# Expert-phase start-up moved under the attention loop: SBUF stage layout, first slot tile and weight loads, kfill fill, table-driven x loads

A Trainium2 kernel in raw Bass, reviewed for correctness before it was run.

## The reference

~~~python
import numpy as np
import jax
import jax.numpy as jnp
def _softmax(x, axis=-1):
    return jax.nn.softmax(x, axis=axis)
def _gelu(x):
    return jax.nn.gelu(x, approximate=True)
def _silu(x):
    return jax.nn.silu(x)
def _sigmoid(x):
    return jax.nn.sigmoid(x)
def _layernorm(x, axis=-1, eps=1e-05):
    m = jnp.mean(x, axis=axis, keepdims=True)
    v = jnp.var(x, axis=axis, keepdims=True)
    return (x - m) / jnp.sqrt(v + eps)
def _scatter_add(tgt, idx, src, axis=0):
    return tgt.at[idx].add(src)
def _segment_sum(src, seg, n):
    return jax.ops.segment_sum(src, seg, n)
kernel_name = 'mk_prb_d1_jaxref_r4_b0a03f'
def setup_inputs(seed: int=0):
    np.random.seed(seed)
    _w = jnp.asarray
    def _L0_attn_setup():
        import jax, jax.numpy as jnp
        import numpy as np
        DIM = 256
        HEADS = 16
        HEAD_DIM = DIM // HEADS
        def _xavier(key, shape):
            fan_out, fan_in = shape
            limit = float(np.sqrt(6.0 / (fan_in + fan_out)))
            return jax.random.uniform(key, shape, jnp.float32, -limit, limit)
        key = jax.random.key(seed)
        kx, kv, kk, kq = jax.random.split(key, 4)
        x = jax.random.normal(kx, (4, 512, DIM), jnp.float32)
        Wv = _xavier(kv, (DIM, DIM))
        Wk = _xavier(kk, (DIM, DIM))
        Wq = _xavier(kq, (DIM, DIM))
        return {'x': x, 'Wq': Wq, 'Wk': Wk, 'Wv': Wv}
    _L0_attn_in = _L0_attn_setup()
    def _L0_ffn_setup():
        import jax, jax.numpy as jnp
        import numpy as np
        from jax import lax
        D = 256
        H = 352
        E = 8
        K = 2
        ROUTER_SCALE = 1.0
        def _expert(x, w1, b1, w3, b3, w2, b2):
            h = jax.nn.silu((x @ w1 + b1) * (x @ w3 + b3))
            return h @ w2 + b2
        key = jax.random.key(seed)
        ks = jax.random.split(key, 16)
        s = 0.02
        inp = {'x': jax.random.normal(ks[0], (2, 512, D), dtype=jnp.float32), 'gate_w': jax.random.normal(ks[1], (E, D), dtype=jnp.float32) * s, 'gate_b': jax.random.normal(ks[2], (E,), dtype=jnp.float32) * s, 'w1': jax.random.normal(ks[3], (E, D, H), dtype=jnp.float32) * s, 'b1': jax.random.normal(ks[4], (E, H), dtype=jnp.float32) * s, 'w3': jax.random.normal(ks[5], (E, D, H), dtype=jnp.float32) * s, 'b3': jax.random.normal(ks[6], (E, H), dtype=jnp.float32) * s, 'w2': jax.random.normal(ks[7], (E, H, D), dtype=jnp.float32) * s, 'b2': jax.random.normal(ks[8], (E, D), dtype=jnp.float32) * s, 'sw1': jax.random.normal(ks[9], (D, H), dtype=jnp.float32) * s, 'sb1': jax.random.normal(ks[10], (H,), dtype=jnp.float32) * s, 'sw3': jax.random.normal(ks[11], (D, H), dtype=jnp.float32) * s, 'sb3': jax.random.normal(ks[12], (H,), dtype=jnp.float32) * s, 'sw2': jax.random.normal(ks[13], (H, D), dtype=jnp.float32) * s, 'sb2': jax.random.normal(ks[14], (D,), dtype=jnp.float32) * s}
        return inp
    _L0_ffn_in = _L0_ffn_setup()
    _d = {'L0_attn_x': _L0_attn_in['x'], 'L0_attn_Wq': _L0_attn_in['Wq'], 'L0_attn_Wk': _L0_attn_in['Wk'], 'L0_attn_Wv': _L0_attn_in['Wv'], 'L0_ffn_gate_w': _L0_ffn_in['gate_w'], 'L0_ffn_gate_b': _L0_ffn_in['gate_b'], 'L0_ffn_w1': _L0_ffn_in['w1'], 'L0_ffn_b1': _L0_ffn_in['b1'], 'L0_ffn_w3': _L0_ffn_in['w3'], 'L0_ffn_b3': _L0_ffn_in['b3'], 'L0_ffn_w2': _L0_ffn_in['w2'], 'L0_ffn_b2': _L0_ffn_in['b2'], 'L0_ffn_sw1': _L0_ffn_in['sw1'], 'L0_ffn_sb1': _L0_ffn_in['sb1'], 'L0_ffn_sw3': _L0_ffn_in['sw3'], 'L0_ffn_sb3': _L0_ffn_in['sb3'], 'L0_ffn_sw2': _L0_ffn_in['sw2'], 'L0_ffn_sb2': _L0_ffn_in['sb2']}
    _x0 = _d['L0_attn_x']
    _d['L0_attn_x'] = jax.random.normal(jax.random.fold_in(jax.random.key(seed), 1), (1, 4096, 256), dtype=_x0.dtype)
    del _x0
    return _d
def reference(L0_attn_x, L0_attn_Wq, L0_attn_Wk, L0_attn_Wv, L0_ffn_gate_w, L0_ffn_gate_b, L0_ffn_w1, L0_ffn_b1, L0_ffn_w3, L0_ffn_b3, L0_ffn_w2, L0_ffn_b2, L0_ffn_sw1, L0_ffn_sb1, L0_ffn_sw3, L0_ffn_sb3, L0_ffn_sw2, L0_ffn_sb2):
    def _L0_attn_ref(x, Wq, Wk, Wv):
        import jax, jax.numpy as jnp
        import numpy as np
        DIM = 256
        HEADS = 16
        HEAD_DIM = DIM // HEADS
        def _xavier(key, shape):
            fan_out, fan_in = shape
            limit = float(np.sqrt(6.0 / (fan_in + fan_out)))
            return jax.random.uniform(key, shape, jnp.float32, -limit, limit)
        B, S, D = x.shape
        H, Hd = (HEADS, HEAD_DIM)
        q = (x @ Wq.T).reshape(B, S, H, Hd)
        k = (x @ Wk.T).reshape(B, S, H, Hd)
        v = (x @ Wv.T).reshape(B, S, H, Hd)
        energy = jnp.einsum('bqhd,bkhd->bhqk', q, k)
        attn = jax.nn.softmax(energy / jnp.sqrt(jnp.float32(D)), axis=-1)
        out = jnp.einsum('bhqk,bkhd->bqhd', attn, v).reshape(B, S, D)
        return out
    def _L0_ffn_ref(x, gate_w, gate_b, w1, b1, w3, b3, w2, b2, sw1, sb1, sw3, sb3, sw2, sb2):
        import jax, jax.numpy as jnp
        import numpy as np
        from jax import lax
        D = 256
        H = 352
        E = 8
        K = 2
        ROUTER_SCALE = 1.0
        def _expert(x, w1, b1, w3, b3, w2, b2):
            h = jax.nn.silu((x @ w1 + b1) * (x @ w3 + b3))
            return h @ w2 + b2
        shape = x.shape
        xf = x.reshape(-1, D)
        T = xf.shape[0]
        scores = jax.nn.softmax(xf @ gate_w.T, axis=-1)
        biased = scores + gate_b
        _, idx = lax.top_k(biased, K)
        w = jnp.take_along_axis(scores, idx, axis=-1) * ROUTER_SCALE
        rw = jnp.zeros((T, E), dtype=xf.dtype).at[jnp.arange(T)[:, None], idx].add(w)
        h = jax.nn.silu((jnp.einsum('td,edh->teh', xf, w1) + b1) * (jnp.einsum('td,edh->teh', xf, w3) + b3))
        oe = jnp.einsum('teh,ehd->ted', h, w2) + b2
        y = jnp.einsum('te,ted->td', rw, oe)
        z = _expert(xf, sw1, sb1, sw3, sb3, sw2, sb2)
        return (y + z).reshape(shape)
    x = L0_attn_x
    xn = _layernorm(x, axis=-1)
    x = x + _L0_attn_ref(xn, L0_attn_Wq, L0_attn_Wk, L0_attn_Wv) + _L0_ffn_ref(xn, L0_ffn_gate_w, L0_ffn_gate_b, L0_ffn_w1, L0_ffn_b1, L0_ffn_w3, L0_ffn_b3, L0_ffn_w2, L0_ffn_b2, L0_ffn_sw1, L0_ffn_sb1, L0_ffn_sw3, L0_ffn_sb3, L0_ffn_sw2, L0_ffn_sb2)
    return x
_drawn_inputs = setup_inputs
def setup_inputs(seed=0):
    import zlib
    import numpy as np
    out = dict(_drawn_inputs(seed))
    spreads = {}
    factors = {'L0_attn_Wq': 3.324,
     'L0_attn_Wk': 3.316,
     'L0_ffn_gate_w': 8.0,
     'L0_ffn_gate_b': 8.0,
     'L0_ffn_w1': 8.0,
     'L0_ffn_b1': 8.0,
     'L0_ffn_w3': 8.0,
     'L0_ffn_b3': 8.0,
     'L0_ffn_w2': 8.0,
     'L0_ffn_b2': 39.977,
     'L0_ffn_sw1': 2.908,
     'L0_ffn_sb1': 42.794,
     'L0_ffn_sw3': 2.891,
     'L0_ffn_sb3': 45.357,
     'L0_ffn_sw2': 2.897,
     'L0_ffn_sb2': 23.328}
    for name, (base, spread) in spreads.items():
        noise = np.random.default_rng([zlib.crc32(name.encode()), seed]).standard_normal(out[name].shape)
        drawn = base * np.exp(spread * noise) if base else spread * noise
        out[name] = jnp.asarray(drawn.astype(out[name].dtype))
    for name, factor in factors.items():
        out[name] = (out[name] * factor).astype(out[name].dtype)
    return out
~~~

## The kernel before

This version passed the check below.

Parts that the change does not touch are left out, as marked.

~~~python
import concourse.bass as bass
from concourse import mybir
from contextlib import ExitStack
T = 4096
D = 256
H = 16
HD = D // H
E = 8
NS = E + 1
F = 352
P = 128
EPS = 1e-5
NT = T // P
CH = 512
NCH = T // CH
TPC = CH // P
DT = D // P
NJ = 2 * DT
NP_ = 3
PAIRS = [(0, 0), (0, 1), (1, 0), (1, 1), (0, 2), (2, 0)]
SROW = HD * len(PAIRS)
ROWS = SROW + NP_
ENERGY_SCALE = 1.0 / 16.0
BOUND_LIMIT = 40.0 * 16.0
GK = 2
SB = 3
NG = -(-NT // GK)
GI = 2 * NG
NPB = 6
NB = NT // 4
ITERS = H * NCH // 2
VC = HD + 1
VW = 32
FT = [128, 128, 96]
STACK_DMAS = 2 * len(PAIRS) + 2
TOP = 2
ST = (TOP * T + E * (CH - 1)) // CH
WDMAS = 5
LN_FIRST = 8
WHALF = 2 * DT * F + 3 * D
def slot_of_group():
    slots, left = [], GI
    while left:
        n = 6 if left % 5 else 5
        slots += list(range(n))
        left -= n
    return slots
SLOT = slot_of_group()
def score_buffer(g):
    return g % GI % SB
def made_after():
    after, step = [[] for _ in range(GI)], -1
    for g in range(SB, GI + SB):
        before = max(x for x in range(g) if score_buffer(x) == score_buffer(g))
        step = max(step, before)
        after[step].append(g)
    return after
AFTER = made_after()
def layer_program(nc, x, wqT, wkT, wvT, gT, gate_b, w1, w3, w2, b13, b2, ident, hones, prefix, ones, steps_c, out):
# ... lines 60 to 64 left out
    ALU = mybir.AluOpType
    ACT = mybir.ActivationFunctionType
    AX = mybir.AxisListType.X
    ds = bass.ds
    ctx = ExitStack()
    with ctx:
        def sb(name, shape, dt):
            return ctx.enter_context(nc.sbuf_tensor(name, shape, dt))
        def sem(name):
            return ctx.enter_context(nc.semaphore(name))
        qk_parts = nc.dram_tensor("qk_parts", (NP_, 2 * D, T), bf16, kind="Internal").ap()
        qshift_parts = nc.dram_tensor("qshift_parts", (NP_, H, T), bf16, kind="Internal").ap()
        kshift = nc.dram_tensor("kshift", (H, T), bf16, kind="Internal").ap()
        xn_rows = nc.dram_tensor("xn_rows", (T, D), f32, kind="Internal").ap()
        slot_x = nc.dram_tensor("slot_x", (ST * CH, D), f32, kind="Internal").ap()
        slot_y = nc.dram_tensor("slot_y", (ST * CH, D), f32, kind="Internal").ap()
        resid = sb("resid", [P, NT, D], f32)
        xnT = sb("xnT", [P, DT, T], f32)
        ident_sb = sb("ident_sb", [P, P], f32)
# ... lines 84 to 102 left out
        pos = sb("pos", [P, NT, TOP], u32)
        tile_c = sb("tile_c", [1, ST, E], f32)
        tile_f = sb("tile_f", [1, ST], f32)
        tile_slot = sb("tile_slot", [1, ST], i32)
        index_s = sb("index_s", [P, TPC, TOP], u32)
        index_g = sb("index_g", [P, 3, TPC, TOP], u32)
        rec = sb("rec", [P, 2, TPC], f32)
        o_n = sb("o_n", [P, 2, TPC, VC], f32)
        kmax = sb("kmax", [H, NCH + 3], f32)
        qmax = sb("qmax", [H, NCH + 2], f32)
        flag_f = sb("flag_f", [1, 4], f32)
        flag_i = sb("flag_i", [1, 1], i32)
        gmax = sb("gmax", [P, 2], f32)
        stage = ExitStack()
        with stage:
            def sa(name, shape, dt):
                return stage.enter_context(nc.sbuf_tensor(name, shape, dt))
            q_stack = sa("q_stack", [P, 2 * T], bf16)
            k_stack = sa("k_stack", [P, 2 * T], bf16)
            probs = sa("probs", [P, NPB, GK * CH], f32)
            v_all = sa("v_all", [P, NT, H * VC + VW - VC], f32)
            spare = sa("spare", [P, 4608], f32)
            v_head = sa("v_head", [P, 2, NT, VW], f32)
            o_sb = sa("o_sb", [P, 2, CH], f32)
        slot_in = sb("slot_in", [P, 2, TPC, D], f32)
        w_raw = sb("w_raw", [P, 2, WHALF], f32)
        w_hi = sb("w_hi", [P, 2, WHALF], f32r)
        w_lo = sb("w_lo", [P, 2, WHALF], f32r)
        x_hi = sb("x_hi", [P, 2, DT * CH], f32r)
        x_lo = sb("x_lo", [P, 2, DT * CH], f32r)
        gate_in = sb("gate_in", [P, 2, CH], f32)
        prod = sb("prod", [P, 2, CH], f32)
        hid = sb("hid", [P, 2, CH], f32)
        hid_hi = sb("hid_hi", [P, 3, CH], f32r)
        hid_lo = sb("hid_lo", [P, 3, CH], f32r)
        y_sb = sb("y_sb", [P, 2, TPC, D], f32)
        got_sb = sb("got_sb", [P, TPC, TOP, D], f32)
        got = [buf[:, :, :, :].rearrange("p a t n -> p (a t n)").rearrange("p (t k n) -> p t k n", t=TPC, k=TOP)
               for buf in (got_sb, slot_in, y_sb)]
        qf = q_stack[:, :].bitcast(f32)
        kf = k_stack[:, :].bitcast(f32)
        xn = qf[:, 0:TPC * D].rearrange("p (t d) -> p t d", t=TPC)
        xc = qf[:, 1024:2048].rearrange("p (t n) -> p t n", t=DT)
        resd = qf[:, 2048:4096].rearrange("p (j n) -> p j n", j=NJ)
        sq = kf[:, 0:1024].bitcast(bf16).rearrange("p (j n) -> p j n", j=NJ)
        wqkv = kf[:, 2048:2048 + 3 * DT * D].rearrange("p (w t n) -> p w t n", w=3, t=DT)
        part = spare[:, 0:3072].bitcast(bf16).rearrange("p (s j n) -> p s j n", s=NP_, j=NJ)
        pflat = probs[:, :, :].rearrange("p a b -> p (a b)")
        kfill = pflat[0:H, 0:T // 2].bitcast(bf16)
        qnorm = pflat[0:H, 2048:2048 + CH]
        sres = pflat[0:H, 2560:2560 + CH]
        spart = pflat[0:H, 3072:3072 + 768].bitcast(bf16).rearrange("p (s n) -> p s n", s=NP_)
        xn_in = spare[:, 0:2048].rearrange("p (b t n) -> p b t n", b=2, t=TPC)
        zeros = spare[:, 2048:3072]
        nmax = spare[:, 3072:3584].rearrange("p (t h) -> p t h", t=NT)
        chosen = spare[:, 3584:3840].rearrange("p (t e) -> p t e", t=NT)
        ranks = spare[:, 3840:4352].rearrange("p (a t e) -> p a t e", a=2, t=NT)
        def w13(w, half):
            return w[:, half, 0:2 * DT * F].rearrange("p (w t n) -> p w t n", w=2, t=DT)
        def w2_of(w, half):
            return w[:, half, 2 * DT * F:WHALF].rearrange("p (t n) -> p t n", t=3)
        PS = ctx.enter_context(nc.psum_tensor("PS", [P, 8 * CH], f32))
        def bank(b, n=1):
            return PS[:, b * CH:(b + n) * CH]
        s_pass = sem("s_pass")
        s_const = sem("s_const")
        s_x = [sem(f"s_x{i}") for i in range(4)]
        s_dve = sem("s_dve")
        s_var = sem("s_var")
        s_std = sem("s_std")
        s_xn = sem("s_xn")
        s_tr = sem("s_tr")
        s_xc = sem("s_xc")
        s_xt = sem("s_xt")
        s_qk = sem("s_qk")
        s_hi = sem("s_hi")
        s_sq = sem("s_sq")
        s_res = sem("s_res")
        s_p2 = sem("s_p2")
        s_p3 = sem("s_p3")
        s_store = sem("s_store")
        s_v = sem("s_v")
        s_vc = sem("s_vc")
        s_lg = sem("s_lg")
        s_rt = sem("s_rt")
        s_nr = sem("s_nr")
        s_nm = sem("s_nm")
        s_mk = sem("s_mk")
        s_bound = sem("s_bound")
        s_grow = sem("s_grow")
        s_gcol = sem("s_gcol")
        s_flag = sem("s_flag")
        s_gload = sem("s_gload")
        s_gs = sem("s_gs")
        s_gr = sem("s_gr")
        s_gneg = sem("s_gneg")
        s_gt = sem("s_gt")
        s_gc = sem("s_gc")
        s_loop = sem("s_loop")
        s_shift = sem("s_shift")
        s_sst = sem("s_sst")
        s_ones = sem("s_ones")
        s_stack = sem("s_stack")
        s_lg_e = sem("s_lg_e")
        s_lg_m = sem("s_lg_m")
        s_scores = sem("s_scores")
        s_exp = sem("s_exp")
        s_vh = sem("s_vh")
        s_pv = sem("s_pv")
        s_osb = sem("s_osb")
        s_red = sem("s_red")
        s_norm = sem("s_norm")
        s_loop_a = sem("s_loop_a")
        s_w = [sem("s_w0"), sem("s_w1")]
        s_b = [sem("s_b0"), sem("s_b1")]
        s_ab = sem("s_ab")
        s_gin = sem("s_gin")
        s_prod = sem("s_prod")
        s_hid = sem("s_hid")
        s_y = sem("s_y")
        s_acc = sem("s_acc")
        s_one = sem("s_one")
        s_xst = sem("s_xst")
        s_nsq = sem("s_nsq")
        s_s1 = sem("s_s1")
        s_s2 = sem("s_s2")
        s_s3 = sem("s_s3")
        s_kroot = sem("s_kroot")
        s_kst = sem("s_kst")
        s_mask = sem("s_mask")
        s_pre = sem("s_pre")
        s_prc = sem("s_prc")
        s_zero = sem("s_zero")
        s_zst = sem("s_zst")
        s_pos = sem("s_pos")
        s_xin = sem("s_xin")
        s_idx = sem("s_idx")
        s_scat = sem("s_scat")
        s_xs = sem("s_xs")
        s_T = sem("s_T")
        s_xsT = sem("s_xsT")
        s_yc = sem("s_yc")
        s_yst = [sem(f"s_yst{i}") for i in range(2)]
        s_idg = sem("s_idg")
        s_got = [sem(f"s_got{i}") for i in range(3)]
        s_used = sem("s_used")
        s_xboth = sem("s_xboth")
        s_wz = sem("s_wz")
        s_xhi = sem("s_xhi")
        s_w13h = sem("s_w13h")
        s_w13 = sem("s_w13")
        s_w2h = sem("s_w2h")
        s_w2 = sem("s_w2")
        s_hhi = sem("s_hhi")
        s_hlo = sem("s_hlo")
        s_hb = sem("s_hb")
        s_sum = sem("s_sum")
        s_kfill = sem("s_kfill")
        s_gst = sem("s_gst")
        s_out = sem("s_out")
        x_v = x[0].rearrange("(a p) d -> p a d", p=P)
        out_v = out[0].rearrange("(a p) d -> p a d", p=P)
        store_v = qk_parts.rearrange("s (j p) t -> s p j t", p=P)
        N_CONST = 10
        def up_bank(w, half, j):
            return bank(2 * w + (half + j) % 2)
        block = ctx.enter_context(nc.Block())
        @block.sync
        def _(sp):
            def load_x(i):
                sp.dma_start(resid[:, 8 * i:8 * i + 8, :], x_v[:, 8 * i:8 * i + 8, :]).then_inc(s_x[i], 16)
            load_x(0)
            for w, src in enumerate((wqT, wkT, wvT)):
                sp.dma_start(wqkv[:, w, :, :], src.rearrange("(t p) n -> p t n", p=P)).then_inc(s_const, 16)
            sp.dma_start(ident_sb[:, :], ident).then_inc(s_const, 16)
            sp.dma_start(gT_sb[:, :, :], gT.rearrange("(t p) n -> p t n", p=P)).then_inc(s_const, 16)
            sp.dma_start(hones_sb[:, :, :], hones).then_inc(s_const, 16)
            sp.dma_start(gb_sb[:, :], gate_b.partition_broadcast(P)).then_inc(s_const, 16)
            sp.dma_start(prefix_sb[:, :], prefix).then_inc(s_const, 16)
            sp.dma_start(ones_sb[:, :], ones).then_inc(s_const, 16)
            sp.dma_start(steps_sb[:, :], steps_c.partition_broadcast(P)).then_inc(s_const, 16)
            for i in range(1, 4):
                load_x(i)
            with sp.Fori(0, NCH) as c:
                for s, ready in enumerate((s_hi, s_p2, s_p3)):
                    sp.wait_ge(ready, c * NJ + NJ)
                    sp.sem_inc(s_pass, 1)
                    sp.dma_start(store_v[s][:, :, ds(c * CH, CH)], part[:, s, :, :]).then_inc(s_store, 16)
                sp.wait_ge(s_s3, c + 1)
                sp.dma_start(qshift_parts[:, :, ds(c * CH, CH)].rearrange("s h t -> h s t"), spart).then_inc(s_sst, 16)
            def load_stack(h, half, done):
                for g, (a, b) in enumerate(PAIRS):
                    sp.dma_start(q_stack[g * HD:(g + 1) * HD, ds(half * T, T)],
                                 qk_parts[a, ds(h * HD, HD), :]).then_inc(done, 16)
                    sp.dma_start(k_stack[g * HD:(g + 1) * HD, ds(half * T, T)],
                                 qk_parts[b, ds(D + h * HD, HD), :]).then_inc(done, 16)
            def load_shift(h, half):
                sp.dma_start(q_stack[SROW:ROWS, ds(half * T, T)],
                             qshift_parts[:, ds(h, 1), :].rearrange("s h t -> (s h) t")).then_inc(s_stack, 16)
# ... lines 302 to 320 left out
            sp.wait_ge(s_mk, 2)
            sp.dma_start(kshift, kfill).then_inc(s_kst, 16)
            sp.wait_ge(s_kst, 16)
            load_shift(0, 0)
# ... lines 325 to 331 left out
            def load_head(h):
                sp.wait_ge(s_stack, h * (16 * STACK_DMAS))
                sp.wait_ge(s_scores, h * (4 * GI) - 4 * GI)
                sp.sem_inc(s_pass, 1)
                load_stack(h, h % 2, s_stack)
# ... lines 337 to 346 left out
            def load_expert(slot, half):
                w13r, w2r = w13(w_raw, half), w2_of(w_raw, half)
                sp.dma_start(w13r[:, 0, :, :],
                             w1[ds(slot, 1), :, :].rearrange("e (t p) n -> p (e t) n", p=P)).then_inc(s_w[half], 16)
# ... lines 351 to 368 left out
            def biases_used(m):
                sp.wait_ge(s_prod, m * 3 + 3)
                sp.sem_inc(s_pass, 1)
            sp.wait_ge(s_pos, 2)
            sp.wait_ge(s_wz, 1)
            for m in range(2):
# ... lines 375 to 394 left out
            for c in range(NCH):
                sp.wait_ge(s_used, c + 1)
                sp.wait_ge(s_yc, ST + c + 1)
                sp.sem_inc(s_pass, 1)
                sp.dma_start(out_v[:, c * TPC:(c + 1) * TPC, :], resid[:, c * TPC:(c + 1) * TPC, :]).then_inc(s_out, 16)
            sp.wait_ge(s_out, 16 * NCH)
        @block.tensor
        def _(pe):
# ... lines 403 to 458 left out
            with pe.If(flag):
                with pe.Fori(0, H) as h:
                    pe.wait_ge(s_gload, h * (32 * len(PAIRS)) + 32 * len(PAIRS))
                    pe.sem_inc(s_pass, 1)
                    with pe.Fori(0, NT) as t:
# ... lines 464 to 476 left out
            def scores(it, g):
                c, lo = g // NG, (g % NG) * GK
                qcol = (it * (2 * CH) + c * CH) % (2 * T)
                kcol = (it // (NCH // 2)) % 2 * T
                for n, kt in enumerate(range(lo, lo + GK)):
                    last = pe.matmul(bank(GK * score_buffer(g) + n), k_stack[0:ROWS, ds(kcol + kt * P, P)],
                                     q_stack[0:ROWS, ds(qcol, CH)], start=True, stop=True)
                last.then_inc(s_scores, 1)
            def values(c, b):
                for j in range(4):
# ... lines 487 to 497 left out
            def iteration(it, first, last):
                for g in range(GI):
                    c, gg = g // NG, g % NG
                    n = it * 2 + c
                    pe.wait_ge(s_exp, it * GI + g + 1)
                    for ahead in AFTER[g]:
                        if ahead < GI:
                            scores(it, ahead)
                        elif not last:
                            if ahead == GI:
                                pe.wait_ge(s_stack, ((it + 1) // (NCH // 2)) * (16 * STACK_DMAS) + 16 * STACK_DMAS)
                            scores(it + 1, ahead - GI)
                    for b in range(NB):
                        if (4 * b + 3) // GK == gg:
# ... lines 512 to 528 left out
            pe.wait_ge(s_prc, 1)
            with pe.Fori(1, ITERS - 1) as it:
                iteration(it, False, False)
            iteration(ITERS - 1, False, True)
            reduce(1, H * NCH - 1)
            def turn(m, half):
                pe.wait_ge(s_xs, m * 16 + 16)
                for dt in range(DT):
# ... lines 537 to 565 left out
                up(m, whalf, half, 0)
                if not first:
                    pe.wait_ge(s_prod, m * 3)
                up(m, whalf, half, 1)
                if not first:
                    down(m - 1, whalf_before)
                pe.wait_ge(s_prod, m * 3 + 1)
                up(m, whalf, half, 2)
            def slots_tile(m, half, first=False, last=False):
                if not last:
                    pe.wait_ge(s_xboth, m + 1)
                    turn(m + 1, 1 - half)
                pe.wait_ge(s_w13, m + 1)
                if not first:
                    pe.wait_ge(s_w2, m)
                tile(m, half, half, 1 - half, first)
            SW = ST % 2
            pe.wait_ge(s_norm, H * NCH)
            pe.wait_ge(s_one, 1)
            turn(0, 0)
            slots_tile(0, 0, first=True)
            with pe.Fori(0, (ST - 3) // 2) as p:
                slots_tile(p * 2 + 1, 1)
                slots_tile(p * 2 + 2, 0)
            slots_tile(ST - 2, 1)
            slots_tile(ST - 1, 0, last=True)
            pe.wait_ge(s_w13, ST + 1)
            tile(ST, SW, SW, 1 - SW)
            pe.wait_ge(s_w2, ST + 1)
            with pe.Fori(0, (NCH - 2) // 2) as p:
                tile(p * 2 + (ST + 1), SW, 1 - SW, SW)
                tile(p * 2 + (ST + 2), SW, SW, SW)
            tile(ST + NCH - 1, SW, 1 - SW, SW)
            down(ST + NCH - 1, SW)
        @block.scalar
        def _(act):
            def root(part, lo, hi):
                act.wait_ge(s_var, part)
                nc.scalar.activation(ln_t[:, 1, lo:hi], ln_t[:, 0, lo:hi], ACT.Sqrt).then_inc(s_std, 1)
            def take_xn(c):
                act.wait_ge(s_tr, c + 1)
# ... lines 607 to 650 left out
            def exps(it, first=False):
                for g in range(GI):
                    if first and g == 4:
                        act.wait_ge(s_lg_m, 1)
                        nc.scalar.activation(rt[:, 0, :, :], rt[:, 1, :, :], ACT.Exp).then_inc(s_lg_e, 1)
                    act.wait_ge(s_scores, it * GI + (g + 1))
                    nc.scalar.activation(probs[:, SLOT[g], :], bank(GK * score_buffer(g), GK), ACT.Exp,
                                         scale=ENERGY_SCALE).then_inc(s_exp, 1)
            exps(0, True)
            with act.Fori(1, ITERS) as it:
                exps(it)
            def tokens_hi(m, half, chunk=None):
# ... lines 663 to 668 left out
                nc.scalar.activation(dst, src, ACT.Copy).then_inc(s_xhi, 1)
            def weights13_hi(m, half):
                act.wait_ge(s_w[half], (m // 2) * (16 * WDMAS) + 16 * WDMAS)
                act.sem_inc(s_pass, 1)
                nc.scalar.activation(w_hi[:, half, 0:2 * DT * F], w_raw[:, half, 0:2 * DT * F], ACT.Copy).then_inc(s_w13h, 1)
            def weights2_hi(half):
                nc.scalar.activation(w_hi[:, half, 2 * DT * F:WHALF], w_raw[:, half, 2 * DT * F:WHALF], ACT.Copy).then_inc(s_w2h, 1)
            def gate(m, half, bhalf, j, shared):
                if j == 0:
# ... lines 678 to 692 left out
                    act.wait_ge(s_y, m)
                act.wait_ge(s_hid, m * 3 + (j + 1))
                nc.scalar.activation(hid_hi[0:FT[j], j, :], hid[0:FT[j], j % 2, :], ACT.Copy).then_inc(s_hhi, 1)
            def work(m, half, bhalf, chunk=None, tokens=True, weights=True, first=False, shared=False):
                if tokens:
                    tokens_hi(m + 1, 1 - half, chunk)
                if weights:
                    weights13_hi(m + 1, 1 - half)
                gate(m, half, bhalf, 0, shared)
                gate(m, half, bhalf, 1, shared)
                hidden(m, 0, first)
                if weights:
                    weights2_hi(1 - half)
                hidden(m, 1, first)
                gate(m, half, bhalf, 2, shared)
                hidden(m, 2, first)
            SW = ST % 2
            tokens_hi(0, 0)
            weights13_hi(0, 0)
            weights2_hi(0)
            work(0, 0, 0, first=True)
            with act.Fori(0, (ST - 3) // 2) as p:
                work(p * 2 + 1, 1, 1)
                work(p * 2 + 2, 0, 0)
            work(ST - 2, 1, 1)
            work(ST - 1, 0, 0, chunk=0)
            work(ST, SW, SW, chunk=1, weights=False, shared=True)
            with act.Fori(0, (NCH - 2) // 2) as p:
                work(p * 2 + (ST + 1), 1 - SW, SW, chunk=p * 2 + 2, weights=False, shared=True)
                work(p * 2 + (ST + 2), SW, SW, chunk=p * 2 + 3, weights=False, shared=True)
            work(ST + NCH - 1, 1 - SW, SW, tokens=False, weights=False, shared=True)
        @block.gpsimd
        def _(pool):
            nc.gpsimd.memset(v_all[:, :, :], 1.0).then_inc(s_ones, 1)
            with pool.Fori(0, NCH) as c:
                for j in range(NJ):
                    pool.wait_ge(s_p2, c * NJ + (j + 1))
                    nc.gpsimd.tensor_tensor(part[:, 2, j, :], resd[:, j, :], part[:, 1, j, :], ALU.subtract).then_inc(s_p3, 1)
                pool.wait_ge(s_s1, c * 2 + 2)
                pool.sem_inc(s_pass, 1)
                nc.gpsimd.tensor_copy(spart[:, 1, :], sres).then_inc(s_s2, 1)
                pool.wait_ge(s_s2, c + 1)
                nc.gpsimd.tensor_tensor(spart[:, 2, :], sres, spart[:, 1, :], ALU.subtract).then_inc(s_s3, 1)
                pool.wait_ge(s_store, c * (16 * NP_) + 16 * NP_)
                pool.wait_ge(s_sst, c * 16 + 16)
                pool.sem_inc(s_pass, 1)
            nc.gpsimd.memset(zeros, 0.0).then_inc(s_zero, 1)
            pool.wait_ge(s_zst, 16 * ST)
            pool.wait_ge(s_pos, 1)
            with pool.Fori(0, NCH // 2) as p:
                for b in range(2):
                    c = p * 2 + b
                    nc.gpsimd.tensor_copy(index_s[:, :, :], pos[:, ds(c * TPC, TPC), :]).then_inc(s_idx, 1)
                    pool.wait_ge(s_idx, c + 1)
                    pool.wait_ge(s_xin, c * 16 + 16)
                    pool.sem_inc(s_pass, 1)
                    for t in range(TPC):
                        for k in range(TOP):
                            nc.gpsimd.indirect_dma_start(
                                out=slot_x, out_offset=bass.IndirectOffsetOnAxis(ap=index_s[:, t, k:k + 1], axis=0),
                                in_=xn_in[:, b, t, :], in_offset=None).then_inc(s_scat, 16)
                    pool.wait_ge(s_scat, c * (16 * TPC * TOP) + 16 * TPC * TOP)
                    pool.sem_inc(s_pass, 1)
            def load_slots(m, half):
                nc.gpsimd.dma_start(slot_in[:, half, :, :],
                                    slot_x[ds(m * CH, CH), :].rearrange("(t p) d -> p t d", p=P)).then_inc(s_xs, 16)
            pool.wait_ge(s_scores, ITERS * GI)
            for half in range(2):
                last = nc.gpsimd.memset(w2_of(w_raw, half)[FT[2]:P, 2, :], 0.0)
            last.then_inc(s_wz, 1)
            load_slots(0, 0)
            pool.wait_ge(s_xs, 16)
            load_slots(1, 1)
            def next_slots(m, half):
                pool.wait_ge(s_T, m - 1)
                pool.wait_ge(s_xs, m * 16)
                pool.sem_inc(s_pass, 1)
                load_slots(m, half)
            with pool.Fori(1, (ST - 1) // 2) as p:
                next_slots(p * 2, 0)
                next_slots(p * 2 + 1, 1)
            next_slots(ST - 1, 0)
            pool.wait_ge(s_yst[0], 16 * ((ST + 1) // 2))
            pool.wait_ge(s_yst[1], 16 * (ST // 2))
            pool.wait_ge(s_T, ST)
            for c in range(NCH):
                b = c % 3
                if c >= 3:
                    pool.wait_ge(s_used, c - 2)
                nc.gpsimd.tensor_copy(index_g[:, b, :, :], pos[:, c * TPC:(c + 1) * TPC, :]).then_inc(s_idg, 1)
                pool.wait_ge(s_idg, c + 1)
                for t in range(TPC):
                    for k in range(TOP):
                        nc.gpsimd.indirect_dma_start(
                            out=got[b][:, t, k, :], out_offset=None, in_=slot_y,
                            in_offset=bass.IndirectOffsetOnAxis(ap=index_g[:, b, t, k:k + 1], axis=0)).then_inc(s_got[b], 16)
        @block.vector
        def _(dve):
            steps = [0]
            def link(ins):
                steps[0] += 1
                ins.then_inc(s_dve, 1)
                dve.wait_ge(s_dve, steps[0])
            V = nc.vector
            def layernorm_factors(part, lo, hi):
                for t in range(lo, hi):
                    if t % 8 == 0:
                        dve.wait_ge(s_x[t // 8], 16)
                    last = V.bn_stats(stats[:, t, :], resid[:, t, :])
                link(last)
                for t in range(lo, hi):
                    last = V.bn_aggr(mv[:, t, :], stats[:, t, :])
                link(last)
                V.tensor_scalar(ln_t[:, 0, lo:hi], mv[:, lo:hi, 1], EPS, None, ALU.add).then_inc(s_var, 1)
                dve.wait_ge(s_var, part)
                dve.wait_ge(s_std, part)
                link(V.reciprocal(rstd[:, lo:hi], ln_t[:, 1, lo:hi]))
                link(V.tensor_tensor(ln_t[:, 2, lo:hi], rstd[:, lo:hi], rstd[:, lo:hi], ALU.mult))
                link(V.tensor_tensor(ln_t[:, 2, lo:hi], ln_t[:, 2, lo:hi], ln_t[:, 0, lo:hi], ALU.mult))
                link(V.tensor_scalar(ln_t[:, 2, lo:hi], ln_t[:, 2, lo:hi], -0.5, 1.5, ALU.mult, ALU.add))
                link(V.tensor_tensor(rstd[:, lo:hi], rstd[:, lo:hi], ln_t[:, 2, lo:hi], ALU.mult))
            def normalise(c):
                for t in range(TPC):
                    last = V.tensor_scalar(xn[:, t, :], resid[:, ds(c * TPC + t, 1), :].rearrange("p a d -> p (a d)"),
                                           mv[:, ds(c * TPC + t, 1), 0], rstd[:, ds(c * TPC + t, 1)],
                                           ALU.subtract, ALU.mult)
# ... lines 819 to 823 left out
            layernorm_factors(2, LN_FIRST, NT)
            dve.wait_ge(s_ones, 1)
            def residuals(c, first_chunk=False, last_chunk=False):
                if not first_chunk:
# ... lines 828 to 845 left out
                V.scalar_tensor_tensor(sres, qnorm, -1.0, spart[:, 0, :], ALU.mult, ALU.subtract).then_inc(s_s1, 1)
                for b in range(2):
                    dve.wait_ge(s_v, c * 2 + (b + 1))
                    V.tensor_copy(v_all[:, ds(c * TPC + 2 * b, 2), 0:H * VC].rearrange("p t (h w) -> p t h w", w=VC)[:, :, :, 0:HD],
                                  bank(4 + b).rearrange("p (t h w) -> p t h w", t=2, w=HD)).then_inc(s_vc, 1)
                dve.wait_ge(s_lg, c + 1)
                V.tensor_copy(logits[:, ds(c * TPC, TPC), :], bank(6)[:, 0:TPC * E].rearrange("p (t e) -> p t e", t=TPC)).then_inc(s_rt, 1)
            residuals(0, first_chunk=True)
            with dve.Fori(1, NCH - 1) as c:
                residuals(c)
            residuals(NCH - 1, last_chunk=True)
            dve.wait_ge(s_nm, NCH)
            dve.wait_ge(s_s1, 2 * NCH)
            link(V.reduce_max(qmax[:, NCH:NCH + 1], qmax[:, 0:NCH], axis=AX))
            V.reduce_max(kmax[:, NCH:NCH + 1], kmax[:, 0:NCH], axis=AX).then_inc(s_mk, 1)
            dve.wait_ge(s_kroot, 1)
            V.tensor_tensor(qmax[:, NCH + 1:NCH + 2], qmax[:, NCH:NCH + 1], kmax[:, NCH + 1:NCH + 2], ALU.mult).then_inc(s_gcol, 1)
            link(V.memset(kfill, 1.0))
            dve.wait_ge(s_grow, 1)
            link(V.reduce_max(flag_f[0:1, 0:1], bank(0)[0:1, 0:H], axis=AX))
            link(V.tensor_scalar(flag_f[0:1, 1:2], flag_f[0:1, 0:1], BOUND_LIMIT, None, ALU.is_le))
            link(V.tensor_scalar(flag_f[0:1, 2:3], flag_f[0:1, 1:2], -1.0, 1.0, ALU.mult, ALU.add))
            V.tensor_copy(flag_i[0:1, 0:1], flag_f[0:1, 2:3]).then_inc(s_flag, 1)
            dve.wait_ge(s_flag, 1)
            V.tensor_scalar(kfill, kfill, kmax[:, NCH + 1:NCH + 2], None, ALU.mult).then_inc(s_kfill, 1)
            dve.wait_ge(s_kfill, 1)
            flag = dve.value_load(flag_i[0:1, 0:1], min_val=0, max_val=1)
            with dve.If(flag):
                with dve.Fori(0, H) as h:
                    with dve.Fori(0, NT) as t:
                        for half in range(2):
                            dve.wait_ge(s_gs, h * (2 * NT) + t * 2 + (half + 1))
                            V.reduce_max(gmax[:, half:half + 1], bank(4 * half, 4), axis=AX).then_inc(s_gr, 1)
                        dve.wait_ge(s_gr, h * (2 * NT) + t * 2 + 2)
                        V.tensor_scalar(nmax[:, ds(t, 1), ds(h, 1)].rearrange("p a b -> p (a b)"), gmax[:, 0:1],
                                        gmax[:, 1:2], -1.0, ALU.max, ALU.mult).then_inc(s_loop, 1)
                        dve.wait_ge(s_loop, h * NT + t + 1)
                V.memset(kfill, 1.0).then_inc(s_gneg, 1)
                dve.wait_ge(s_gneg, 1)
                dve.wait_ge(s_gt, 1)
# ... lines 886 to 896 left out
            def copy_v(c, h):
                V.tensor_copy(v_head[:, c, :, :], v_all[:, :, ds(h * VC, VW)]).then_inc(s_vh, 1)
            copy_v(0, 0)
            copy_v(1, 0)
# ... lines 901 to 926 left out
            def places():
# ... lines 928 to 941 left out
                for k, oh in enumerate((oh1, oh2)):
                    link(V.tensor_tensor(t1, at, oh, ALU.mult))
                    link(V.reduce_sum(posf[:, :, k], t1, axis=AX))
                V.tensor_copy(pos[:, :, :], posf[:, :, :]).then_inc(s_pos, 1)
                link(V.tensor_tensor(tile_c[:, :, :], steps_sb[0:1, 2 * E:2 * E + ST].unsqueeze(2).to_broadcast([1, ST, E]),
                                     end[0:1, :].unsqueeze(1).to_broadcast([1, ST, E]), ALU.is_ge))
                link(V.reduce_sum(tile_f[:, :], tile_c[:, :, :], axis=AX))
                link(V.tensor_scalar(tile_f[:, :], tile_f[:, :], float(E - 1), 1.0, ALU.min, ALU.add))
                V.tensor_copy(tile_slot[:, :], tile_f[:, :]).then_inc(s_pos, 1)
            def output(it, c):
                dve.wait_ge(s_pv, it * 2 + (c + 1))
# ... lines 953 to 962 left out
                dve.wait_ge(s_loop_a, it * 6 + (3 * c + 2))
                dst = resid[:, ds(((it % (NCH // 2)) * 2 + c) * TPC, TPC), ds((it // (NCH // 2)) * HD, HD)]
                V.tensor_tensor(dst, dst, o_n[:, c, :, 0:HD], ALU.add).then_inc(s_loop_a, 1)
            output(0, 0)
# ... lines 967 to 970 left out
            places()
            with dve.Fori(1, ITERS) as it:
                for c in range(2):
                    output(it, c)
            dve.wait_ge(s_loop_a, ITERS * 6)
            dve.wait_ge(s_scat, 16 * NT * TOP)
            V.memset(hid_hi[FT[2]:FT[2] + 1, 2, :].bitcast(f32), 1.0)
            V.memset(hid_lo[FT[2]:FT[2] + 1, 2, :].bitcast(f32), 0.0).then_inc(s_one, 1)
            dve.wait_ge(s_one, 1)
            def tokens_lo(m, half, chunk=None):
                dve.wait_ge(s_xhi, m + 1)
                if chunk is None:
                    src, hi, dst = bank(4, 2), x_hi[:, half, :].bitcast(f32), x_lo[:, half, :]
                else:
                    src = xnT[:, :, ds(chunk * CH, CH)]
                    hi = x_hi[:, half, :].bitcast(f32).rearrange("p (t n) -> p t n", t=DT)
                    dst = x_lo[:, half, :].rearrange("p (t n) -> p t n", t=DT)
                V.tensor_tensor(dst, src, hi, ALU.subtract).then_inc(s_xboth, 1)
            def weights13_lo(m, half):
                dve.wait_ge(s_w13h, m + 1)
                V.tensor_tensor(w_lo[:, half, 0:2 * DT * F], w_raw[:, half, 0:2 * DT * F],
                                w_hi[:, half, 0:2 * DT * F].bitcast(f32), ALU.subtract).then_inc(s_w13, 1)
            def weights2_lo(m, half):
                dve.wait_ge(s_w2h, m + 1)
                V.tensor_tensor(w_lo[:, half, 2 * DT * F:WHALF], w_raw[:, half, 2 * DT * F:WHALF],
                                w_hi[:, half, 2 * DT * F:WHALF].bitcast(f32), ALU.subtract).then_inc(s_w2, 1)
            def product(m, half, bhalf, j, first=False):
                dve.wait_ge(s_gin, m * 3 + (j + 1))
# ... lines 999 to 1011 left out
            def add_shared(c):
                dve.wait_ge(s_y, c + (ST + 1))
                dst = resid[:, ds(c * TPC, TPC), :].rearrange("p t n -> p (t n)")
                V.tensor_tensor(dst, dst, bank(6, 2), ALU.add).then_inc(s_yc, 1)
                dve.wait_ge(s_yc, c + (ST + 1))
            def combine(c):
                b = c % 3
                dve.wait_ge(s_got[b], (c // 3 + 1) * (16 * TPC * TOP))
                for k in range(TOP):
                    for t in range(TPC):
                        row = resid[:, c * TPC + t, :]
                        last = V.scalar_tensor_tensor(row, got[b][:, t, k, :], weight[:, c * TPC + t, k:k + 1], row, ALU.mult, ALU.add)
                    if k == 0:
                        last.then_inc(s_sum, 1)
                        dve.wait_ge(s_sum, c + 1)
                last.then_inc(s_used, 1)
                dve.wait_ge(s_used, c + 1)
            def work(m, half, bhalf, output, chunk=None, tokens=True, weights=True, first=False):
                if tokens:
                    tokens_lo(m + 1, 1 - half, chunk)
                if weights:
                    weights13_lo(m + 1, 1 - half)
                product(m, half, bhalf, 0, first)
                product(m, half, bhalf, 1, first)
                output()
                hidden_lo(m, 0)
                if weights:
                    weights2_lo(m + 1, 1 - half)
                hidden_lo(m, 1)
                product(m, half, bhalf, 2, first)
                hidden_lo(m, 2)
            SW = ST % 2
            tokens_lo(0, 0)
            weights13_lo(0, 0)
            weights2_lo(0, 0)
            work(0, 0, 0, lambda: None, first=True)
            work(1, 1, 1, lambda: keep(0, 0, wait=False))
            work(2, 0, 0, lambda: keep(1, 1, wait=False))
            with dve.Fori(1, (ST - 3) // 2) as p:
                work(p * 2 + 1, 1, 1, lambda: keep(p * 2, 0))
                work(p * 2 + 2, 0, 0, lambda: keep(p * 2 + 1, 1))
            work(ST - 2, 1, 1, lambda: keep(ST - 3, 0))
            work(ST - 1, 0, 0, lambda: keep(ST - 2, 1), chunk=0)
            for c in range(NCH):
                work(ST + c, (ST + c) % 2, SW, lambda: add_shared(c - 1) if c else keep(ST - 1, 0),
                     chunk=c + 1, tokens=(c < NCH - 1), weights=False)
                if c >= 1:
                    combine(c - 1)
            combine(NCH - 1)
            add_shared(NCH - 1)
def kernel(**inputs):
# ... lines 1063 to 1089 left out
    aps = [nc.dram_tensor("in_" + n, v.shape, mb.dt.from_np(v.dtype), kind="ExternalInput").ap() for n, v in arrays.items()]
    out = nc.dram_tensor("out_0", (1, T, D), mb.dt.float32, kind="ExternalOutput").ap()
# ... lines 1092 to 1095 left out
~~~

## The change

The change lets the expert phase start before attention ends. `spare` moves to the front of the stage and grows so that `w_raw` and the first half of `slot_in` fall inside it, so the first expert weights and first slot tile can load once routing is done. The first PE transposes and the first weight split are issued earlier, and the fill of `kfill` moves from the Vector engine to GpSimd at kernel start. Loads of x are driven by a table `X_LOADS`, and three unused semaphores are dropped.

~~~diff
--- before.py
+++ after.py
@@ -36,8 +36,9 @@
 TOP = 2
 ST = (TOP * T + E * (CH - 1)) // CH
 WDMAS = 5
 LN_FIRST = 8
+X_LOADS = (0, 8, 16, 24, NT)
 WHALF = 2 * DT * F + 3 * D
 def slot_of_group():
     slots, left = [], GI
     while left:
@@ -116,17 +117,17 @@
         stage = ExitStack()
         with stage:
             def sa(name, shape, dt):
                 return stage.enter_context(nc.sbuf_tensor(name, shape, dt))
+            spare = sa("spare", [P, 2 * WHALF + TPC * D], f32)
             q_stack = sa("q_stack", [P, 2 * T], bf16)
             k_stack = sa("k_stack", [P, 2 * T], bf16)
             probs = sa("probs", [P, NPB, GK * CH], f32)
             v_all = sa("v_all", [P, NT, H * VC + VW - VC], f32)
-            spare = sa("spare", [P, 4608], f32)
             v_head = sa("v_head", [P, 2, NT, VW], f32)
             o_sb = sa("o_sb", [P, 2, CH], f32)
+        w_raw = sb("w_raw", [P, 2, WHALF], f32)
         slot_in = sb("slot_in", [P, 2, TPC, D], f32)
-        w_raw = sb("w_raw", [P, 2, WHALF], f32)
         w_hi = sb("w_hi", [P, 2, WHALF], f32r)
         w_lo = sb("w_lo", [P, 2, WHALF], f32r)
         x_hi = sb("x_hi", [P, 2, DT * CH], f32r)
         x_lo = sb("x_lo", [P, 2, DT * CH], f32r)
@@ -187,9 +188,8 @@
         s_rt = sem("s_rt")
         s_nr = sem("s_nr")
         s_nm = sem("s_nm")
         s_mk = sem("s_mk")
-        s_bound = sem("s_bound")
         s_grow = sem("s_grow")
         s_gcol = sem("s_gcol")
         s_flag = sem("s_flag")
         s_gload = sem("s_gload")
@@ -219,9 +219,8 @@
         s_gin = sem("s_gin")
         s_prod = sem("s_prod")
         s_hid = sem("s_hid")
         s_y = sem("s_y")
-        s_acc = sem("s_acc")
         s_one = sem("s_one")
         s_xst = sem("s_xst")
         s_nsq = sem("s_nsq")
         s_s1 = sem("s_s1")
@@ -239,9 +238,8 @@
         s_idx = sem("s_idx")
         s_scat = sem("s_scat")
         s_xs = sem("s_xs")
         s_T = sem("s_T")
-        s_xsT = sem("s_xsT")
         s_yc = sem("s_yc")
         s_yst = [sem(f"s_yst{i}") for i in range(2)]
         s_idg = sem("s_idg")
         s_got = [sem(f"s_got{i}") for i in range(3)]
@@ -269,9 +267,10 @@
         block = ctx.enter_context(nc.Block())
         @block.sync
         def _(sp):
             def load_x(i):
-                sp.dma_start(resid[:, 8 * i:8 * i + 8, :], x_v[:, 8 * i:8 * i + 8, :]).then_inc(s_x[i], 16)
+                lo, hi = X_LOADS[i], X_LOADS[i + 1]
+                sp.dma_start(resid[:, lo:hi, :], x_v[:, lo:hi, :]).then_inc(s_x[i], 16)
             load_x(0)
             for w, src in enumerate((wqT, wkT, wvT)):
                 sp.dma_start(wqkv[:, w, :, :], src.rearrange("(t p) n -> p t n", p=P)).then_inc(s_const, 16)
             sp.dma_start(ident_sb[:, :], ident).then_inc(s_const, 16)
@@ -280,9 +279,9 @@
             sp.dma_start(gb_sb[:, :], gate_b.partition_broadcast(P)).then_inc(s_const, 16)
             sp.dma_start(prefix_sb[:, :], prefix).then_inc(s_const, 16)
             sp.dma_start(ones_sb[:, :], ones).then_inc(s_const, 16)
             sp.dma_start(steps_sb[:, :], steps_c.partition_broadcast(P)).then_inc(s_const, 16)
-            for i in range(1, 4):
+            for i in range(1, len(X_LOADS) - 1):
                 load_x(i)
             with sp.Fori(0, NCH) as c:
                 for s, ready in enumerate((s_hi, s_p2, s_p3)):
                     sp.wait_ge(ready, c * NJ + NJ)
@@ -579,11 +578,11 @@
                 if not first:
                     pe.wait_ge(s_w2, m)
                 tile(m, half, half, 1 - half, first)
             SW = ST % 2
+            turn(0, 0)
             pe.wait_ge(s_norm, H * NCH)
             pe.wait_ge(s_one, 1)
-            turn(0, 0)
             slots_tile(0, 0, first=True)
             with pe.Fori(0, (ST - 3) // 2) as p:
                 slots_tile(p * 2 + 1, 1)
                 slots_tile(p * 2 + 2, 0)
@@ -706,10 +705,10 @@
                 hidden(m, 1, first)
                 gate(m, half, bhalf, 2, shared)
                 hidden(m, 2, first)
             SW = ST % 2
+            weights13_hi(0, 0)
             tokens_hi(0, 0)
-            weights13_hi(0, 0)
             weights2_hi(0)
             work(0, 0, 0, first=True)
             with act.Fori(0, (ST - 3) // 2) as p:
                 work(p * 2 + 1, 1, 1)
@@ -722,9 +721,10 @@
                 work(p * 2 + (ST + 2), SW, SW, chunk=p * 2 + 3, weights=False, shared=True)
             work(ST + NCH - 1, 1 - SW, SW, tokens=False, weights=False, shared=True)
         @block.gpsimd
         def _(pool):
-            nc.gpsimd.memset(v_all[:, :, :], 1.0).then_inc(s_ones, 1)
+            nc.gpsimd.memset(v_all[:, :, :], 1.0)
+            nc.gpsimd.memset(kfill, 1.0).then_inc(s_ones, 1)
             with pool.Fori(0, NCH) as c:
                 for j in range(NJ):
                     pool.wait_ge(s_p2, c * NJ + (j + 1))
                     nc.gpsimd.tensor_tensor(part[:, 2, j, :], resd[:, j, :], part[:, 1, j, :], ALU.subtract).then_inc(s_p3, 1)
@@ -755,14 +755,15 @@
                     pool.sem_inc(s_pass, 1)
             def load_slots(m, half):
                 nc.gpsimd.dma_start(slot_in[:, half, :, :],
                                     slot_x[ds(m * CH, CH), :].rearrange("(t p) d -> p t d", p=P)).then_inc(s_xs, 16)
-            pool.wait_ge(s_scores, ITERS * GI)
+            pool.wait_ge(s_pos, 2)
             for half in range(2):
                 last = nc.gpsimd.memset(w2_of(w_raw, half)[FT[2]:P, 2, :], 0.0)
             last.then_inc(s_wz, 1)
             load_slots(0, 0)
             pool.wait_ge(s_xs, 16)
+            pool.wait_ge(s_scores, ITERS * GI)
             load_slots(1, 1)
             def next_slots(m, half):
                 pool.wait_ge(s_T, m - 1)
                 pool.wait_ge(s_xs, m * 16)
@@ -795,10 +796,10 @@
                 dve.wait_ge(s_dve, steps[0])
             V = nc.vector
             def layernorm_factors(part, lo, hi):
                 for t in range(lo, hi):
-                    if t % 8 == 0:
-                        dve.wait_ge(s_x[t // 8], 16)
+                    if t in X_LOADS:
+                        dve.wait_ge(s_x[X_LOADS.index(t)], 16)
                     last = V.bn_stats(stats[:, t, :], resid[:, t, :])
                 link(last)
                 for t in range(lo, hi):
                     last = V.bn_aggr(mv[:, t, :], stats[:, t, :])
@@ -859,9 +860,8 @@
             link(V.reduce_max(qmax[:, NCH:NCH + 1], qmax[:, 0:NCH], axis=AX))
             V.reduce_max(kmax[:, NCH:NCH + 1], kmax[:, 0:NCH], axis=AX).then_inc(s_mk, 1)
             dve.wait_ge(s_kroot, 1)
             V.tensor_tensor(qmax[:, NCH + 1:NCH + 2], qmax[:, NCH:NCH + 1], kmax[:, NCH + 1:NCH + 2], ALU.mult).then_inc(s_gcol, 1)
-            link(V.memset(kfill, 1.0))
             dve.wait_ge(s_grow, 1)
             link(V.reduce_max(flag_f[0:1, 0:1], bank(0)[0:1, 0:H], axis=AX))
             link(V.tensor_scalar(flag_f[0:1, 1:2], flag_f[0:1, 0:1], BOUND_LIMIT, None, ALU.is_le))
             link(V.tensor_scalar(flag_f[0:1, 2:3], flag_f[0:1, 1:2], -1.0, 1.0, ALU.mult, ALU.add))
@@ -1040,10 +1040,10 @@
                 hidden_lo(m, 1)
                 product(m, half, bhalf, 2, first)
                 hidden_lo(m, 2)
             SW = ST % 2
+            weights13_lo(0, 0)
             tokens_lo(0, 0)
-            weights13_lo(0, 0)
             weights2_lo(0, 0)
             work(0, 0, 0, lambda: None, first=True)
             work(1, 1, 1, lambda: keep(0, 0, wait=False))
             work(2, 0, 0, lambda: keep(1, 1, wait=False))
~~~

## The check

The check is the build for the chip, then a run in the instruction-level simulator with its race detector on. The run must end, and the outputs must be finite and agree with the reference within bounds. The ways it can end:

A. it passes
B. a data race: two accesses to the same memory (SBUF, PSUM or DRAM) that nothing orders, a PSUM bank conflict among them
C. a semaphore race: a wait that different increments can meet, or an increment or clear that is not ordered with a wait and can change what the wait sees
D. deadlock or hang: instructions wait on each other for ever, whether the build finds the cycle, the simulator stops, or the run times out
E. NaN or inf turns up in an output or on the way
F. wrong values: finite, but they differ from the reference by more than the check allows
G. a read of memory that was never written or still holds another tile's data, or an access out of bounds
H. the build refuses the kernel: no space, an operand or instruction that the hardware rules do not allow, or a check of the builder such as low-precision accumulation
I. the chip stops the program with an error

## The review, before the run

**Layout.** With WHALF = 2176, `spare` is 5376 fp32, which is 21504 B.
- Stage offsets: spare 0, q_stack 21504, k_stack 37888, probs 54272, v_all 78848, v_head 115584, o_sb 123776, end 127872.
- Later tensors: w_raw 0–17408, slot_in 17408–25600, w_hi to 43008, w_lo to 60416, x_hi to 68608, x_lo to 76800, gate_in to 80896, ending with got_sb at 117760.
- The peak grows by 3072 B. resid, xnT and the stage take 193408 B of about 208 KiB, leaving about 19 KiB for small tables. That should fit, but the list of those tables is partly hidden.

**w_raw over spare (least trusted).** It covers `part`, `xn_in`, `zeros`, `nmax`, `chosen` and `ranks`, which end exactly at element 4352.
- Pool reaches the new memset after its scatter loop. That loop waited for all of `s_xin` and `s_scat`, and `pool.wait_ge(s_zst, 16 * ST)` came before it. So `xn_in` and `zeros` are dead.
- `pool.wait_ge(s_pos, 2)` covers `chosen` and `ranks`. The second `s_pos` increment is the last instruction of `places()`, and their reads are linked before it.
- PE reads `nmax` only before the main loop, and DVE waits `s_gt` for that.
- SP loads weights after `s_pos` 2 and `s_wz` 1, so the DMAs inherit all of this. Nothing writes spare afterwards, so the zero rows at partitions 97–127 survive.

**slot_in.** Half 0 is elements 4352–5376 of spare, which no view uses. Its source `slot_x` is complete by `s_scat`. Half 1 lies on the first 4096 B of q_stack, and `pool.wait_ge(s_scores, ITERS * GI)` still precedes `load_slots(1, 1)`. `s_xs` reaches 16 before the second load is issued.

**PE `turn(0, 0)` before `s_norm`.** It writes banks 4–5, which are score buffer 2. The last iteration waits `s_exp` up to 63·32+32 = 2048, so every exp has read its bank. The DVE normalisation should be in banks 6–7, since 0–5 rotate for scores. `s_norm` and `s_one` still precede `up` and `down`. `turn` needs only `s_xs` ≥ 16, which no longer depends on the end of attention, and the last `reduce` is issued before it. No cycle appears.

**ACT reorder.** `weights13_hi(0, 0)` writes w_hi half 0, bytes 25600–31232, all in q_stack. ACT has already waited for score 2048 in `exps`. `tokens_hi` writes x_hi half 0 over probs slots 1–2. `s_T` follows the final `reduce`, which needs the copy to `o_sb` and hence the last value matmul.

**DVE reorder.** w_lo half 0 lies in k_stack, and `s_w13h` follows all scores. x_lo lies in probs, and DVE has waited `s_loop_a` ≥ 384. The memsets of hid_hi and hid_lo now both fall in v_all, whose last reader `copy_v` is on DVE itself and is covered by that same `s_loop_a` wait. Counts are unchanged: `s_w13h`, `s_w13`, `s_xhi` and `s_xboth` each get the same increment per tile.

**kfill.** Pool fills probs elements 0–2047 on 16 partitions. The phase-one views there (`qnorm`, `sres`, `spart`) begin at 2048. DVE waits `s_ones` before `residuals`, long before the `kfill` multiply. The v_all memset now has no increment of its own. Per the Trainium skill's GPSIMD Engine Reference, each core takes instructions in order and completion needs all eight cores, so the second memset's increment covers the first. The old pair of memsets ending in `last.then_inc(s_wz, 1)` relied on the same thing. Removing one `link` keeps its counter consistent, because `steps[0]` is counted in Python.

**Small items.** `X_LOADS` gives the same four ranges and waits as before. `s_bound`, `s_acc` and `s_xsT` appear in no visible line. No arithmetic changes, and w2 padding rows are still zeroed before ACT reads them.

**Remaining doubt.** The hidden lines could hold another view of spare or probs, or a use of a removed semaphore. The detector might also treat the unsignalled Pool memset strictly.

A 88%, B 5%, C 1%, D 1%, E 0.5%, F 1%, G 1%, H 2%, I 0.5%

Forecast: A

## The result

The version passed the check.

## Which parts matter

Each of these was run through the same check:

- the change without its part at lines 243 to 284 (from `s_xsT = sem("s_xsT")`) of the kernel before: passed the check
- the change without its part at lines 726 to 765 (from `nc.gpsimd.memset(v_all[:, :, :], 1.0).then_inc(s_ones, 1)`) of the kernel before: read memory that it had not written, or went out of bounds ("RuntimeError: Attempt to read data for sbuf tensor probs (id: 44) accessed memory that's uninitialized")
- the change without its part at lines 799 to 1045 (from `if t % 8 == 0:`) of the kernel before: passed the check

## Why

The riskiest part is the new overlap. `w_raw` now starts at byte 0 of the stage region, and so does `spare`. With WHALF = 2176 the two halves of `w_raw` take elements 0–4351 of `spare`, exactly where its last view, `ranks`, ends. The first half of `slot_in` takes elements 4352–5375, which no shown view uses; `q_stack` begins at element 5376. So none of the memory filled early belongs to the attention loop.

The old users of `spare` finish first, by these lines:
- `zeros`: `pool.wait_ge(s_zst, 16 * ST)`.
- `xn_in`: the waits on `s_xin` and `s_scat` in Pool's scatter loop, which also complete `slot_x`.
- `part`: `pool.wait_ge(s_store, c * (16 * NP_) + 16 * NP_)`.
- `nmax`: written in DVE's flag branch, which has `dve.wait_ge(s_gt, 1)` and stands ahead of `places()`; its reader is not shown.
- `chosen` and `ranks`: `pool.wait_ge(s_pos, 2)`. The last instruction of `places()` gives the second increment.

SP waits for `s_pos` 2 and `s_wz` 1 before its weight loads, so it inherits this order.

Had `slot_in` stayed ahead of `w_raw`, `w_raw` would have covered bytes 8192–25599 and reached past 21504 into `q_stack`, while scores still read it (not run).

Only half of `slot_in` may be filled early. Half 1 lies on the first 4096 bytes of `q_stack`, the first 2048 query columns of the even heads. `pool.wait_ge(s_scores, ITERS * GI)` still stands before `load_slots(1, 1)`. Moving that load above the wait would overwrite live queries (not run). `pool.wait_ge(s_xs, 16)` stands between the two loads, so their increments on `s_xs` cannot mix.

`turn(0, 0)` may precede `s_norm` because it appears to use banks 4 and 5, which `tokens_lo` reads. Those are score buffer 2, and the PE has waited for `s_exp` up to 63·32 + 32 = 2048, so all exps have read them. The `s_norm` and `s_one` waits still precede `up`, which writes banks 0–3, and `down`, whose result is read from banks 6–7.

On ACT, `weights13_hi(0, 0)` writes bytes 25600–31231, inside `q_stack`. ACT has by then waited for every score in `exps`. On DVE, `weights13_lo(0, 0)` writes inside `k_stack` and waits for `s_w13h`, which follows those scores. In these calls both engines make the same increments as before.

For `kfill` the ablations decide. Pool now fills it, and DVE's fill is gone. With the Pool part left out, nothing outside the flag branch fills it, and the run stopped on "Attempt to read data for sbuf tensor probs (id: 44) accessed memory that's uninitialized". `kfill` is a view of `probs`, so the multiply `V.tensor_scalar(kfill, kfill, ...)` is the likely reader; the message does not name the instruction. In the full version DVE's `s_ones` wait comes far ahead of that multiply. The phase-one views on these partitions begin at element 2048, where `kfill` ends.

With the DVE part left out, `link(V.memset(kfill, 1.0))` comes back as a second fill, and the run passes. That run also keeps the old `tokens_lo`, `weights13_lo` order beside ACT's new order, so the two engines need not match there. The part with the load table and a dropped semaphore is not needed for correctness either.

Not settled: the layout, the early `turn` and ACT's order were not left out separately. The bank of the last attention transposes, ACT's wait before `tokens_hi`, and whether the check enters the flag branch are not shown.

## On a chip

The increment on the `kfill` memset now stands for the `v_all` memset as well, yet `kfill` covers only partitions 0–15, which belong to one GpSimd core. The Trainium skill's GPSIMD Engine Reference says that an instruction completes when all eight cores are done, that idle cores send a dummy request, and that a core starts the next instruction as soon as it finishes its share of the one before, so the increment covers both memsets; the long stretch of layernorm work that DVE does before it touches `v_all` orders nothing.

## The review in hindsight

The forecast was right. The step that decided it was the byte layout: `w_raw` ends with `ranks`, half 0 of `slot_in` falls on "elements 4352–5376 of spare, which no view uses", and half 1 stays behind the score wait. It also placed the `kfill` fill before its reader, which fits the pass; the run without the Pool part shows that the fill is needed.

One step holds as written: "completion needs all eight cores, so the second memset's increment covers the first". The `kfill` memset works on one core's partitions and the other seven are idle in it, but each core still takes instructions in order. The comparison with the memsets ending in `last.then_inc(s_wz, 1)` does not carry over, because both of those cover the same partitions and so the same cores.

## What to carry to other kernels

When buffers are laid over an earlier phase so that loads can start sooner, work out byte ranges for every tensor and name, for each old view underneath, the wait that ends it; a buffer that only half fits needs a separate wait for each half. When an initialising write moves from one engine to another, treat the added and the removed line as one pair: here the removal without the addition read unwritten memory, while the addition without the removal passed. When one increment comes to stand for two GpSimd instructions, put it on the later one.
